# A change to a kernel

A Trainium2 kernel in raw Bass. Each change is traced through the code before it is run; then its result is given, and at the end why.

## The inputs

From the reference program:

~~~python
kernel_name = 'mk_conv_seq_d4_conv_nchw256_r2_3ae6a3'
~~~

The reference program's inputs, by name, type and shape:

~~~text
x: float32 [4, 128, 96, 96]
L0_conv_mag_w: float32 [128, 128]
L0_conv_mag_b: float32 [128]
L0_conv_phase_w: float32 [256, 256]
L0_conv_phase_b: float32 [256]
L0_conv_mag_gamma: float32 [128]
L0_conv_mag_beta: float32 [128]
L0_conv_mag_mean: float32 [128]
L0_conv_mag_var: float32 [128]
L0_conv_phase_gamma: float32 [256]
L0_conv_phase_beta: float32 [256]
L0_conv_phase_mean: float32 [256]
L0_conv_phase_var: float32 [256]
L0_conv_alpha: float32 [1]
L1_conv_cv1_w: float32 [64, 128]
L1_conv_cv1_b: float32 [64]
L1_conv_scale_w: float32 [1, 64, 1, 1]
L1_conv_in_proj_w: float32 [128, 64]
L1_conv_conv_w: float32 [64, 1, 3, 3]
L1_conv_conv_b: float32 [64]
L1_conv_x_proj_w: float32 [4, 10, 64]
L1_conv_dt_w: float32 [4, 64, 8]
L1_conv_dt_b: float32 [4, 64]
L1_conv_A_logs: float32 [256, 1]
L1_conv_Ds: float32 [256]
L1_conv_ln_g: float32 [64]
L1_conv_ln_b: float32 [64]
L1_conv_out_proj_w: float32 [64, 64]
L1_conv_cv2_w: float32 [128, 64]
L1_conv_cv2_b: float32 [128]
L2_conv_cpe1_w: float32 [128, 1, 3, 3]
L2_conv_cpe1_b: float32 [128]
L2_conv_n1_g: float32 [128]
L2_conv_n1_b: float32 [128]
L2_conv_inproj_w: float32 [128, 128]
L2_conv_inproj_b: float32 [128]
L2_conv_actproj_w: float32 [128, 128]
L2_conv_actproj_b: float32 [128]
L2_conv_dwc_w: float32 [128, 1, 3, 3]
L2_conv_dwc_b: float32 [128]
L2_conv_qk_w: float32 [128, 256]
L2_conv_qk_b: float32 [256]
L2_conv_lepe_w: float32 [128, 1, 3, 3]
L2_conv_lepe_b: float32 [128]
L2_conv_outproj_w: float32 [128, 128]
L2_conv_outproj_b: float32 [128]
L2_conv_cpe2_w: float32 [128, 1, 3, 3]
L2_conv_cpe2_b: float32 [128]
L2_conv_n2_g: float32 [128]
L2_conv_n2_b: float32 [128]
L2_conv_fc1_w: float32 [128, 512]
L2_conv_fc1_b: float32 [512]
L2_conv_fc2_w: float32 [512, 128]
L2_conv_fc2_b: float32 [128]
L3_conv_weight: float32 [128, 128, 3, 3]
~~~

## The kernel

This version passes the check below. Parts that the changes do not touch are left out, as marked.

~~~python
from contextlib import ExitStack
import numpy as np
import concourse.bass as bass
from concourse import mybir
F32 = mybir.dt.float32
BF16 = mybir.dt.bfloat16
ACT = mybir.ActivationFunctionType
ALU = mybir.AluOpType
ds = bass.ds
P = 128
CM = 64
ROWS = 8
HALF = ROWS // 2
BANK = 512
CREDIT = 3
HEADS = 8
RANK = 8
EPS = 1e-5
TAPS = [(0, 0), (0, -1), (0, 1), (-1, 0), (1, 0), (-1, -1), (-1, 1), (1, -1), (1, 1)]
TERM_TAPS = (1, 2)
VECTOR_TAPS = (3, 4, 5, 6)
CHAIN = 1 + len(TERM_TAPS) + len(VECTOR_TAPS)
HOST_COLS = ["mag_b", "mag_gamma", "mag_beta", "mag_mean", "mag_var", "ph_b", "ph_gamma", "ph_beta", "ph_mean", "ph_var",
# ... lines 24 to 26 left out
CHIP_COLS = ["fc1_o", "mag_s", "mag_o", "mag_ns", "mag_no", "ph_s", "ph_o", "ph_ns", "ph_no", "nalpha", "xc_b", "z_b",
             "in_o", "act_o", "q_b1", "q_nb", "w3_s", "ksum", "zero", "one", "eps", "tiny", "Dsum", "root", "root2"]
def tap_column(tap):
    return 3 * (tap[0] + 1) + tap[1] + 1
def pipelined(eng, count, stages):
    deepest = max(lag for lag, _ in stages)
    def step(t, parity, whole):
        for lag, stage in stages:
            if whole or 0 <= t - lag < count:
                stage(t - lag, (parity - lag) % 2)
    start = min(deepest + 1, count)
    pairs = (count - 1 - start) // 2
    for t in range(start):
        step(t, t % 2, False)
    if pairs >= 2:
        with eng.Fori(0, pairs, 1) as k:
            for u in range(2):
                step(2 * k + (start + u), (start + u) % 2, True)
        start += 2 * pairs
    for t in range(start, count + deepest):
        step(t, t % 2, False)
def build(nc, t, out):
    B, _, S, _ = t["x"].shape
    NB = S // ROWS
    N = S * S
    BLK = ROWS * S
    HC = HALF * S
    SP = S + 2
    NT = BLK // P
    REGION = max(SP * SP, 25 * BLK // 2)
    QUARTER = BLK // 4
    def done(i, b):
        return i * NB + (b + (1 + CREDIT))
    def steps(i, b, each, step):
        return i * (NB * each) + (b * each + step)
    def landed(i, b, p):
        return i * (8 * NB) + (b * 8 + (16 - 8 * p))
    ctx = ExitStack()
    with ctx:
        def sb(name, shape, dt=F32):
            return ctx.enter_context(nc.sbuf_tensor(name, shape, dt))
        def sem(name):
            return ctx.enter_context(nc.semaphore(name))
        psum = ctx.enter_context(nc.psum_tensor("psum", [P, 8, BANK], F32))
        def pair(bank):
            return psum[:, bank:bank + 2, 0:HC]
        def rows_of(ap):
            return ap.rearrange("p a (r w) -> p a r w", w=S)
        R = [sb(f"region{k}", [P, REGION]) for k in range(4)]
        def padded(k):
            return R[k][:, 0:SP * SP].rearrange("p (h w) -> p h w", w=SP)
        def flat(k, b):
            return R[k][:, ds(BLK * b, BLK)]
        def prow(k, b, dh=0, dw=0, rows=ROWS, skip=0):
            return padded(k)[:, ds(ROWS * b + (1 + dh + skip), rows), 1 + dw:1 + dw + S]
        work = sb("work", [P, 8 * BLK])
        relu_tile = sb("relu_tile", [P, BLK])
        def tile(n):
            return work[:, n * BLK:(n + 1) * BLK]
        def region_tile(k, n):
            return R[k][:, n * BLK:(n + 1) * BLK]
        def halves(ap):
            return ap.rearrange("p (a c) -> p a c", a=2)
        def by_rows(ap):
            return ap.rearrange("p (a r w) -> p a r w", a=2, w=S)
        names = {}
        def mat(name, cols=P, rows=P, dt=F32):
            names[name] = sb("m_" + name, [rows, cols], dt)
            return names[name]
        ident = mat("ident")
# ... lines 97 to 117 left out
        fc2 = mat("fc2", 4 * P)
        w3 = mat("w3", 9 * P, dt=BF16)
        def tapped(i, conv, b):
            return i * (4 * NB) + (b + (convs.index(conv) * NB + 1 + CREDIT))
        def termed(i, conv, b):
            return i * (3 * NB) + (b + (("cpe1", "dwc", "cpe2").index(conv) * NB + 1))
# ... lines 124 to 130 left out
        def col(name, n=0, rows=slice(0, P)):
            return cols[rows, at[name] + n:at[name] + n + 1]
        def tap_weight(conv, tap):
            return col("taps", 9 * convs.index(conv) + tap_column(tap))
        def chain_tap(eng, i, conv, n, k, tile_of):
            def stage(b, p):
                tgt = by_row(tile_of(p))
                eng.wait_ge(tap_done[n - 1], tapped(i, conv, b))
                eng.scalar_tensor_tensor(out=tgt, in0=prow(k, b, *TAPS[n]), scalar=tap_weight(conv, TAPS[n]), in1=tgt,
                                         op0=ALU.mult, op1=ALU.add).then_inc(tap_done[n], 1)
            return stage
        def chain_tile(conv, n, p):
            return region_tile(0, 2 * n + p) if conv == "cpe2" else tile((0, 4, 6)[n] + p)
        block_signals = []
        def signal(name, owner):
            s = sem(name)
            block_signals.append((s, owner))
            return s
# ... lines 149 to 166 left out
        b_act = signal("b_act", "a")
        c_sets = []
        for d in "fr":
            c_sets.append({k: signal(f"c{d}_{k}", o) for k, o in (
                ("dt", "p"), ("B", "p"), ("C", "p"), ("abs", "a"), ("relu", "a"), ("exp", "a"), ("log", "a"), ("step", "v"), ("decay", "a"),
                ("du", "g"), ("bu", "v"), ("h", "v"), ("hc", "v"), ("y", "g")) if d + k != "fy"})
        d_rows = signal("d_rows", "v")
        d_turned = signal("d_turned", "a")
# ... lines 175 to 183 left out
        e1 = {k: signal(f"e1_{k}", o) for k, o in (
            ("conv", "p"), ("t", "v"), ("yc", "p"), ("sq", "a"), ("var", "p"), ("log", "a"), ("rstd", "a"), ("tn", "v"))}
        e2_mm = signal("e2_mm", "p")
        e2_ti = signal("e2_ti", "v")
# ... lines 188 to 246 left out
        def credit(eng, owner):
            for s, o in block_signals:
                if o == owner:
                    eng.sem_inc(s, CREDIT * (4 if s is g_fc1 or s is g_gelu else 1))
            for n, s in enumerate(tap_done):
                if owner == ("a" if n == 0 else "g" if n in TERM_TAPS else "v"):
                    eng.sem_inc(s, CREDIT)
        def all_done(eng, i, *signals):
            eng.wait_ge(ready, 1)
            for s in signals:
                k = 4 if s is g_fc1 or s is g_gelu else 1
                eng.wait_ge(s, i * (NB * k) + (NB + CREDIT) * k)
        L0_ALL = (l0_high, l0_mm, l0_relu, l0_out)
        A_ALL = (a_mm, a_xc, a_act)
        B_ALL = (b_first, b_second, *b_taps, b_mm, b_act)
        C_ALL = [tuple(c.values()) for c in c_sets]
        D_ALL = (d_rows, d_turned, d_yc, d_sq, d_var, d_log, d_rstd, d_norm, d_gate, d_mm, d_out)
# ... lines 264 to 267 left out
        G_ALL = (g_fc1, g_gelu, g_fc2, g_x3, g_sign)
        H_ALL = (h_mm, h_scale)
# ... lines 270 to 301 left out
        for k in range(4):
            lo, hi = P * k + CM * (k % 2), P * k + CM * (k % 2) + CM
            late_loads.append((xp_r[:, lo:hi], t["x_proj"][k, 0:RANK, :]))
            late_loads.append((dt_r[:, lo:hi], t["dt_wT"][k]))
        for sweep in range(2):
            for half in range(2):
                for what in range(2):
                    c0 = P * (2 * sweep + what) + CM * half
                    late_loads.append((bc_r[half:half + 1, c0:c0 + CM],
                                       t["x_proj"][2 * sweep + half, RANK + what:RANK + what + 1, :]))
        def scan_tap(n):
            return (-1, n - 1) if n < 3 else (1, n - 4)
        def by_row(ap):
            return ap.rearrange("p (r w) -> p r w", w=S)
        def is_first(b):
            return isinstance(b, int) and b == 0
        def following(b):
            return b if isinstance(b, int) and b == NB - 1 else b + 1
        def kcs(p):
            return R[3][:, (2 + 2 * p) * BLK:(4 + 2 * p) * BLK].rearrange("p (n c) -> p n c", n=NT)
        def tok_table(p, which):
            v = region_tile(3, 6 + p).rearrange("p (s n j) -> p s n j", s=2, n=NT)[:, which]
            return v.unsqueeze(3).broadcast_to((P, NT, CM, 2))
        def by_pairs(ap):
            return ap.rearrange("p n (j e) -> p n j e", e=2)
        def by_tile(ap):
            return ap.rearrange("p (n c) -> p n c", n=NT)
        def signs():
            return R[1][:, :].bitcast(BF16)[:, 0:SP * SP].rearrange("p (h w) -> p h w", w=SP)
        def pad_rows(k, b, parts, up=0):
            return padded(k)[parts, ds(ROWS * b + (1 - up), ROWS), 1:1 + S].rearrange("p (a r) w -> p a r w", a=2)
        def token_psum(p):
            v = psum[:, 3 * p:3 * p + 3, :].rearrange("p a c -> p (a c)")[:, 0:NT * 2 * P]
            return v.rearrange("p (n c) -> p n c", c=2 * P)
        def quarter(n):
            return R[2][:, n * QUARTER:(n + 1) * QUARTER]
# ... lines 338 to 347 left out
        out_low = R[2][:, 48 * QUARTER:50 * QUARTER]
        def sweep_block(sweep, b):
            return b if sweep == 0 else b * (-1) + (NB - 1)
        block = ctx.enter_context(nc.Block())
        @block.sync
# ... lines 353 to 362 left out
                def load_x(b, p):
                    sp.wait_ge(l0_high, done(i, b - 2))
                    sp.dma_start(x_tile[p], t["x"][ds(i, 1), :, ds(ROWS * b, ROWS), :]
                                 .rearrange("a c h w -> (a c) (h w)")).then_inc(x_in[p], 16)
                def load_tok_table(b, p):
                    sp.wait_ge(f1_kc, done(i, b - 2))
                    sp.wait_ge(f1_ks, done(i, b - 2))
                    sp.dma_start(region_tile(3, 6 + p), t["tab_tok"][ds(b, 1), :, :].rearrange("a p n -> (a p) n"))\
                        .then_inc(f1_tab[p], 16)
                def load_ch_table(b, p):
                    sp.wait_ge(f2_qc, done(i, b - 2))
                    sp.wait_ge(f2_qs, done(i, b - 2))
                    sp.dma_start(R[3][:, 2 * p * BLK:(2 * p + 2) * BLK],
                                 t["tab_ch"][ds(b, 1), :, :].rearrange("a p n -> (a p) n")).then_inc(f2_tab[p], 16)
                def store(b, p):
                    sp.wait_ge(h_scale, done(i, b))
                    sp.dma_start(out[ds(i, 1), :, ds(ROWS * b, ROWS), :].rearrange("a c h w -> (a c) (h w)"),
                                 tile(p)).then_inc(h_store[p], 16)
# ... lines 381 to 390 left out
        def _(g):
            credit(g, "g")
            g.wait_ge(ready, 1)
            with g.Fori(0, B, 1) as i:
                def clear_frame(image, last=1):
                    g.memset(image[:, 0:1, :], 0.0)
                    g.memset(image[:, SP - last:SP, :], 0.0)
                    g.memset(image[:, 1:SP - last, 0:1], 0.0)
                    g.memset(image[:, 1:SP - last, SP - 1:SP], 0.0).then_inc(borders, 1)
# ... lines 400 to 402 left out
                def first_sum(b, p):
                    g.wait_ge(b_first, done(i, b))
                    g.wait_ge(b_second, done(i, b))
                    g.wait_ge(b_taps[3], done(i, b - 2))
                    g.tensor_tensor(tile(4 + p), tile(p), tile(2 + p), ALU.add).then_inc(b_taps[0], 1)
                pipelined(g, NB, [(1, first_sum)])
                for sweep in range(2):
                    c = c_sets[sweep]
                    def du(b, p):
                        g.wait_ge(c["step"], done(i, b))
                        g.wait_ge(c["h"], done(i, b - 2))
                        g.tensor_tensor(tile(2 + p), tile(p), flat(2, sweep_block(sweep, b)), ALU.mult)\
                            .then_inc(c["du"], 1)
                    def add_y(b, p):
                        y = flat(3, sweep_block(sweep, b))
                        g.wait_ge(c["hc"], done(i, b))
                        g.tensor_tensor(y, y, tile(4 + p), ALU.add).then_inc(c["y"], 1)
                    if sweep == 0:
                        pipelined(g, NB, [(0, du)])
                    else:
                        pipelined(g, NB, [(0, du), (1, add_y)])
                def gate(b, p):
                    z = flat(1, b)[0:CM]
                    g.wait_ge(d_norm, done(i, b))
                    g.tensor_tensor(z, tile(2 + p)[0:CM], z, ALU.mult).then_inc(d_gate, 1)
                pipelined(g, NB, [(0, gate)])
                def add_term(conv, n):
                    def stage(b, p):
                        g.wait_ge(term_done[n], termed(i, conv, b))
                        g.wait_ge(tap_done[n - 1], tapped(i, conv, b))
                        g.tensor_tensor(chain_tile(conv, n, p), chain_tile(conv, n - 1, p), chain_tile(conv, n, p),
                                        ALU.add).then_inc(tap_done[n], 1)
                    return stage
# ... lines 436 to 442 left out
                def ksum(b, p):
                    g.wait_ge(ready, 1)
                    g.wait_ge(f1_k, done(i, b))
                    if isinstance(b, int) and b == 0:
                        g.tensor_copy(tile(6), tile(p)).then_inc(f1_ksum, 1)
                    else:
                        g.wait_ge(f1_ksum, done(i, b - 1))
                        g.tensor_tensor(tile(6), tile(6), tile(p), ALU.add).then_inc(f1_ksum, 1)
                pipelined(g, NB, [(3, ksum)])
                def turned(b, p):
                    g.wait_ge(f2_phi, done(i, b))
                    g.wait_ge(f2_tab[p], landed(i, b, p))
                    g.wait_ge(f2_num, done(i, b - 2))
                    g.tensor_tensor(region_tile(3, 4 + p), tile(p), region_tile(3, 2 * p), ALU.mult).then_inc(f2_qc, 1)
                    g.tensor_tensor(region_tile(3, 6 + p), tile(p), region_tile(3, 2 * p + 1), ALU.mult).then_inc(f2_qs, 1)
                def ta(b, p):
                    g.wait_ge(f2_nz, done(i, b))
                    g.wait_ge(f2_lepe, done(i, b))
                    g.tensor_tensor(tile(2 + p), tile(6 + p), tile(2 + p), ALU.add).then_inc(f2_sum, 1)
                    g.wait_ge(f2_sum, done(i, b))
                    g.tensor_tensor(tile(2 + p), tile(2 + p), flat(2, b), ALU.mult).then_inc(f2_ta, 1)
# ... lines 464 to 470 left out
        def _(a):
            credit(a, "a")
            a.wait_ge(setup_loaded, 16 * len(loads))
            a.wait_ge(setup_vec, 2)
            a.activation(col("root"), col("mag_var"), ACT.Sqrt, bias=col("eps"))
            a.activation(col("root2"), col("ph_var"), ACT.Sqrt, bias=col("eps"))
            a.activation(w3[:, :], w3_T, ACT.Sign)
            a.activation(w3_nat, w3_nat, ACT.Abs, accum_out=col("w3_s"))
            a.activation(col("l1_A0"), col("l1_A0"), ACT.Exp)
            a.activation(col("l1_A1"), col("l1_A1"), ACT.Exp).then_inc(setup_act, 1)
            a.wait_ge(ready, 1)
            with a.Fori(0, B, 1) as i:
                def relus(b, p):
                    a.wait_ge(l0_mm, done(i, b))
                    a.wait_ge(l0_out, done(i, b - 2))
                    low = psum[:, 4 + p, 0:QUARTER]
                    a.activation(low_pos[p], low, ACT.Relu, bias=col("mag_o"), scale=col("mag_s"))
                    a.activation(low_neg[p], low, ACT.Relu, bias=col("mag_no"), scale=col("mag_ns"))
                    a.activation(halves(hs_pos[p]), pair(2 * p), ACT.Relu, bias=col("ph_o"), scale=col("ph_s"))
                    a.activation(halves(hs_neg[p]), pair(2 * p), ACT.Relu, bias=col("ph_no"), scale=col("ph_ns"))\
                        .then_inc(l0_relu, 1)
                pipelined(a, NB, [(0, relus)])
                def silu_z(b, p):
                    a.wait_ge(a_mm, done(i, b))
                    a.activation(pad_rows(3, b, slice(CM, P), up=1), rows_of(pair(2 * p))[CM:P], ACT.Identity,
                                 bias=col("xc_b", rows=slice(CM, P)))
                    a.activation(halves(flat(1, b)), pair(4 + 2 * p), ACT.Silu, bias=col("z_b")).then_inc(a_act, 1)
                a.wait_ge(borders, i * 5 + 1)
                pipelined(a, NB, [(0, silu_z)])
                def silu_u(b, p):
                    a.wait_ge(b_mm, done(i, b))
                    a.activation(halves(flat(2, b)[0:CM]), pair(2 * p)[0:CM], ACT.Silu, bias=col("l1_cb", rows=slice(0, CM)))
                    turned = R[2][CM:P, 0:N].rearrange("p (w h) -> p h w", h=S)[:, ds(ROWS * b, ROWS), :]
                    a.activation(turned.rearrange("p (a r) w -> p a r w", a=2), rows_of(pair(2 * p))[CM:P], ACT.Silu,
                                 bias=col("l1_cb", rows=slice(CM, P))).then_inc(b_act, 1)
                def first_terms(b, p):
                    a.wait_ge(a_xc, done(i, following(b)))
                    a.wait_ge(b_taps[0], done(i, b - 2))
                    for n, signal_of in enumerate((b_first, b_second)):
                        a.activation(by_row(tile(2 * n + p)), prow(3, b, *scan_tap(n)), ACT.Copy, scale=col("l1taps", n))\
                            .then_inc(signal_of, 1)
                for p in range(2):
                    a.wait_ge(h_store[p], i * (8 * NB) + 16)
                pipelined(a, NB, [(0, first_terms), (3, silu_u)])
                for sweep in range(2):
                    c = c_sets[sweep]
                    def soft(b, p):
                        a.wait_ge(c["dt"], done(i, b))
                        a.wait_ge(c["decay"], done(i, b - 2))
                        a.wait_ge(c["du"], done(i, b - 2))
                        a.activation(halves(tile(p)), pair(2 * p), ACT.Abs, bias=col(f"l1_dtb{sweep}")).then_inc(c["abs"], 1)
                        a.wait_ge(c["abs"], done(i, b))
                        a.activation(tile(p), tile(p), ACT.Exp, scale=-1.0).then_inc(c["exp"], 1)
                        a.wait_ge(c["exp"], done(i, b))
                        a.activation(tile(p), tile(p), ACT.Ln, bias=col("one")).then_inc(c["log"], 1)
                        a.wait_ge(c["step"], done(i, b - 1))
                        a.activation(halves(relu_tile[:, :]), pair(2 * p), ACT.Relu, bias=col(f"l1_dtb{sweep}"))\
                            .then_inc(c["relu"], 1)
                    def decay(b, p):
                        a.wait_ge(c["step"], done(i, b))
                        a.wait_ge(c["hc" if sweep == 0 else "y"], done(i, b - 2))
                        a.activation(tile(4 + p), tile(p), ACT.Exp, scale=col(f"l1_A{sweep}")).then_inc(c["decay"], 1)
                    a.preload_act_table_set("natural_log_exp_and_others")
                    pipelined(a, NB, [(1, decay), (0, soft)])
                def turned(b, p):
                    a.wait_ge(d_yc, done(i, b - 2))
                    y = R[3][CM:P, 0:N].rearrange("p (w h) -> p h w", h=S)[:, ds(ROWS * b, ROWS), :]
                    a.activation(by_row(tile(4 + p))[CM:P], y, ACT.Copy).then_inc(d_turned, 1)
                def squares(b, p):
                    a.wait_ge(d_yc, done(i, b))
                    a.wait_ge(d_norm, done(i, b - 2))
                    a.activation(halves(tile(p)), pair(2 * p), ACT.Square).then_inc(d_sq, 1)
                def root(b, p):
                    a.wait_ge(d_var, done(i, b))
                    a.activation(halves(tile(p)), pair(4), ACT.Ln, bias=col("eps")).then_inc(d_log, 1)
                    a.wait_ge(d_log, done(i, b))
                    a.activation(tile(p), tile(p), ACT.Exp, scale=-0.5).then_inc(d_rstd, 1)
                a.preload_act_table_set("natural_log_exp_and_others")
                all_done(a, i, c_sets[1]["y"])
                pipelined(a, NB, [(2, root), (0, turned), (1, squares)])
                def first_tap(conv, k, tile_of, free):
                    def stage(b, p):
                        free(b)
                        a.activation(by_row(tile_of(p)), prow(k, b), ACT.Identity, scale=tap_weight(conv, TAPS[0]),
                                     bias=col(conv + "_b")).then_inc(tap_done[0], 1)
                    return stage
                def terms(conv, k, lag, rows, used):
                    def free(b):
                        a.wait_ge(tap_done[1], tapped(i, conv, b - 2))
                        a.wait_ge(rows, done(i, following(b)))
                    return [(lag, first_tap(conv, k, lambda p: chain_tile(conv, 0, p), free))] +\
                        [(lag, term(conv, n, k, used)) for n in TERM_TAPS]
                def term(conv, n, k, used):
                    def stage(b, p):
                        if n == TERM_TAPS[-1]:
                            a.wait_ge(used, done(i, b - 2))
                        else:
                            a.wait_ge(tap_done[n + 1], tapped(i, conv, b - 2))
                        a.activation(by_row(chain_tile(conv, n, p)), prow(k, b, *TAPS[n]), ACT.Copy,
                                     scale=tap_weight(conv, TAPS[n])).then_inc(term_done[n], 1)
                    return stage
                def squares(b, p):
                    a.wait_ge(e1["yc"], done(i, b))
                    a.wait_ge(e1["tn"], done(i, b - 2))
                    a.activation(halves(tile(2 + p)), pair(2 + 2 * p), ACT.Square).then_inc(e1["sq"], 1)
                def root(b, p):
                    a.wait_ge(e1["var"], done(i, b))
                    a.activation(halves(tile(2 + p)), pair(6), ACT.Ln, bias=col("eps")).then_inc(e1["log"], 1)
                    a.wait_ge(e1["log"], done(i, b))
                    a.activation(tile(2 + p), tile(2 + p), ACT.Exp, scale=-0.5).then_inc(e1["rstd"], 1)
                all_done(a, i, d_gate)
                a.preload_act_table_set("natural_log_exp_and_others")
                pipelined(a, NB, terms("cpe1", 0, 0, d_out, e1["t"]) + [(3, squares), (4, root)])
                def silu_act(b, p):
                    a.wait_ge(e2_mm, done(i, b))
                    a.activation(halves(flat(2, b)), pair(2), ACT.Silu, bias=col("act_o")).then_inc(e2_act, 1)
                def silu_v(b, p):
                    a.wait_ge(e2_sum, done(i, b))
                    a.activation(prow(0, b), by_row(tile(2 + p)), ACT.Silu).then_inc(e2_v, 1)
                a.wait_ge(borders, i * 5 + 3)
                pipelined(a, NB, terms("dwc", 3, 3, e2_ti, e2_sum) + [(5, silu_v), (0, silu_act)])
                def stage(b, p):
                    a.wait_ge(e2_v, done(i, b))
                    a.wait_ge(f1_mm, done(i, b - 2))
                    a.activation(by_row(region_tile(3, p)), prow(0, b), ACT.Copy).then_inc(f1_stage, 1)
                def key_exp(b, p):
                    kin = token_psum(p)
                    a.wait_ge(f1_min, done(i, b))
                    a.activation(tile(2 + p), tile(2 + p), ACT.Exp).then_inc(f1_exp, 1)
                    a.wait_ge(f1_mm, done(i, b))
                    a.wait_ge(f1_kv, done(i, b - 2))
                    a.activation(by_tile(tile(4 + p)), kin[:, :, P:2 * P], ACT.Copy).then_inc(f1_vT, 1)
                a.preload_act_table_set("natural_log_exp_and_others")
                pipelined(a, NB, [(0, stage), (2, key_exp)])
                def query_exp(b, p):
                    a.wait_ge(f2_q, done(i, b))
                    a.wait_ge(f2_phi, done(i, b - 2))
                    a.activation(halves(region_tile(3, 8 + p)), pair(0), ACT.Relu, scale=-1.0, bias=col("q_nb"))\
                        .then_inc(f2_min, 1)
                    a.wait_ge(f2_min, done(i, b))
                    a.activation(region_tile(3, 8 + p), region_tile(3, 8 + p), ACT.Exp, scale=-1.0).then_inc(f2_exp, 1)
                def reciprocal(b, p):
                    a.wait_ge(f2_den, done(i, b))
                    a.activation(halves(region_tile(3, 10 + p)), pair(2), ACT.Ln, bias=col("tiny")).then_inc(f2_log, 1)
                    a.wait_ge(f2_log, done(i, b))
                    a.activation(region_tile(3, 10 + p), region_tile(3, 10 + p), ACT.Exp, scale=-1.0).then_inc(f2_z, 1)
# ... lines 617 to 620 left out
                def g_squares(b, p):
                    a.wait_ge(g_yc, done(i, b))
                    a.wait_ge(g_tn, done(i, b - 2))
                    a.activation(halves(tile(2 + p)), pair(2), ACT.Square).then_inc(g_sq, 1)
                def g_root(b, p):
                    a.preload_act_table_set("natural_log_exp_and_others")
                    a.wait_ge(g_var, done(i, b))
                    a.activation(halves(tile(2 + p)), pair(6), ACT.Ln, bias=col("eps")).then_inc(g_log, 1)
                    a.wait_ge(g_log, done(i, b))
                    a.activation(tile(2 + p), tile(2 + p), ACT.Exp, scale=-0.5).then_inc(g_rstd, 1)
                def gelu(j):
                    def stage(b, p):
                        a.wait_ge(g_fc1, steps(i, b, 4, 4 * CREDIT + j + 1))
                        a.activation(halves(tile(4 + j)), pair(0), ACT.Gelu, bias=col("fc1_o", j)).then_inc(g_gelu, 1)
                    return stage
                def sign(b, p):
                    a.wait_ge(g_x3, done(i, b))
                    a.activation(signs()[:, ds(ROWS * b + 1, ROWS), 1:1 + S],
                                 flat(3, b).rearrange("p (r w) -> p r w", w=S), ACT.Sign).then_inc(g_sign, 1)
# ... lines 640 to 643 left out
                def scale_out(b, p):
                    a.wait_ge(h_mm, done(i, b))
                    a.wait_ge(h_store[p], landed(i, b, p))
                    a.activation(halves(tile(p)), pair(2 * p), ACT.Copy, scale=col("w3_s")).then_inc(h_scale, 1)
                pipelined(a, NB, [(0, scale_out)])
        @block.tensor
        def _(pe):
# ... lines 651 to 670 left out
            def product(bank, terms):
                for s in range(2):
                    for n, (weights, moving) in enumerate(terms):
                        last = pe.matmul(psum[:, bank + s, 0:HC], weights[:, :], moving(s),
                                         start=(n == 0), stop=(n == len(terms) - 1))
                return last
            def flat_rows(k, b):
                return lambda s: R[k][:, ds(BLK * b + HC * s, HC)]
            def image_rows(k, b, dh=0, dw=0):
                return lambda s: prow(k, b, dh, dw, rows=HALF, skip=HALF * s)
            def static(ap):
                return lambda s: ap[:, HC * s:HC * (s + 1)]
            def taps(conv, k, b):
                return [(d, image_rows(k, b, *tap)) for d, tap in zip(diag[conv], TAPS[CHAIN:])]
            with pe.Fori(0, B, 1) as i:
                def l0(b, p):
                    pe.wait_ge(l0_high, done(i, b))
                    pe.wait_ge(l0_relu, done(i, b - 2))
                    product(2 * p, [(ph_a, lambda s: high[p][:, 1 + HALF * s:1 + HALF * (s + 1), :]),
                                    (ph_b, lambda s: high[p][:, HALF * s:HALF * (s + 1), :])])
                    pe.matmul(psum[:, 4 + p, 0:QUARTER], magT[:, :], low_wide[p][:, 0::2], start=True, stop=True)\
                        .then_inc(l0_mm, 1)
                pipelined(pe, NB, [(0, l0)])
                def xz(b, p):
                    pe.wait_ge(l0_out, done(i, b))
                    pe.wait_ge(a_xc, done(i, b - 2))
                    pe.wait_ge(a_act, done(i, b - 2))
                    product(2 * p, [(w_xc, image_rows(0, b))])
                    product(4 + 2 * p, [(w_z, image_rows(0, b))]).then_inc(a_mm, 1)
                all_done(pe, i, l0_relu)
                pipelined(pe, NB, [(0, xz)])
                def l1_conv(b, p):
                    pe.wait_ge(b_act, done(i, b - 2))
                    pe.wait_ge(b_taps[3], done(i, b))
                    product(2 * p, [(dwl1, image_rows(3, b, *scan_tap(5))), (same_half, static(tile(6 + p)))])\
                        .then_inc(b_mm, 1)
                pipelined(pe, NB, [(3, l1_conv)])
                for sweep in range(2):
                    c = c_sets[sweep]
                    def dt(b, p):
                        pe.wait_ge(c["step"], done(i, b - 2))
                        product(2 * p, [(w_dt[sweep], flat_rows(2, sweep_block(sweep, b)))]).then_inc(c["dt"], 1)
                    def bc(b, p):
                        if sweep == 1 and is_first(b):
                            pe.wait_ge(c_sets[0]["bu"], done(i, NB - 1))
                            pe.wait_ge(c_sets[0]["hc"], done(i, NB - 1))
                        pe.wait_ge(c["bu"], done(i, b - 1))
                        product(4, [(w_B[sweep], flat_rows(2, sweep_block(sweep, b)))]).then_inc(c["B"], 1)
                        pe.wait_ge(c["hc"], done(i, b - 1))
                        product(6, [(w_C[sweep], flat_rows(2, sweep_block(sweep, b)))]).then_inc(c["C"], 1)
                    all_done(pe, i, b_act if sweep == 0 else c_sets[0]["step"])
                    pipelined(pe, NB, [(0, dt), (2, bc)])
                def yc(b, p):
                    pe.wait_ge(d_norm, done(i, b - 2))
                    pe.wait_ge(d_rows, done(i, b))
                    pe.wait_ge(d_turned, done(i, b))
                    product(2 * p, [(cen64, static(tile(4 + p)))]).then_inc(d_yc, 1)
                def var(b, p):
                    pe.wait_ge(d_sq, done(i, b))
                    pe.wait_ge(d_log, done(i, b - 1))
                    product(4, [(avg128, static(tile(p)))]).then_inc(d_var, 1)
                def l1_out(b, p):
                    pe.wait_ge(d_gate, done(i, b))
                    pe.wait_ge(d_out, done(i, b - 1))
                    product(6, [(w_l1out, flat_rows(1, b))]).then_inc(d_mm, 1)
                pipelined(pe, NB, [(4, l1_out), (2, var), (1, yc)])
                def convolve(b, p):
                    pe.wait_ge(e1["t"], done(i, b - 1))
                    pe.wait_ge(d_out, done(i, following(b)))
                    product(0, taps("cpe1", 0, b)).then_inc(e1["conv"], 1)
                def centre(b, p):
                    pe.wait_ge(e1["t"], done(i, b))
                    pe.wait_ge(e1["tn"], done(i, b - 2))
                    product(2 + 2 * p, [(cen128, image_rows(1, b))]).then_inc(e1["yc"], 1)
                def var(b, p):
                    pe.wait_ge(e1["sq"], done(i, b))
                    pe.wait_ge(e1["log"], done(i, b - 1))
                    product(6, [(avg128, static(tile(2 + p)))]).then_inc(e1["var"], 1)
                all_done(pe, i, d_norm)
                pipelined(pe, NB, [(3, centre), (4, var), (1, convolve)])
                def in_act(b, p):
                    pe.wait_ge(e2_ti, done(i, b - 1))
                    pe.wait_ge(e2_act, done(i, b - 1))
                    product(0, [(w_in, flat_rows(2, b))])
                    product(2, [(w_act, flat_rows(2, b))]).then_inc(e2_mm, 1)
                def dwc(b, p):
                    pe.wait_ge(e2_ti, done(i, following(b)))
                    pe.wait_ge(e2_sum, done(i, b - 2))
                    product(4 + 2 * p, taps("dwc", 3, b)).then_inc(e2_conv, 1)
                all_done(pe, i, e1["tn"])
                pipelined(pe, NB, [(4, dwc), (0, in_act)])
                def keys(b, p):
                    kin = token_psum(p)
                    pe.wait_ge(f1_stage, done(i, b))
                    pe.wait_ge(f1_bias, done(i, b - 2))
                    pe.wait_ge(f1_vT, done(i, b - 2))
                    for n in range(NT):
                        tokens = region_tile(3, p)[:, P * n:P * (n + 1)]
                        pe.matmul(kin[:, n, 0:P], tokens, w_k[:, :], start=True, stop=True)
                        last = pe.transpose(kin[:, n, P:2 * P], tokens, ident[:, :])
                    last.then_inc(f1_mm, 1)
                def kv_sum(b, p):
                    pe.wait_ge(f1_vT, done(i, b))
                    pe.wait_ge(f1_kc, done(i, b))
                    pe.wait_ge(f1_ks, done(i, b))
                    for n in range(NT):
                        first = isinstance(b, int) and b == 0 and n == 0
                        final = isinstance(b, int) and b == NB - 1 and n == NT - 1
                        last = pe.matmul(psum[:, 6, 0:2 * P], tile(4 + p)[:, P * n:P * (n + 1)], kcs(p)[:, n, :],
                                         start=first, stop=final)
                    last.then_inc(f1_kv, 1)
# ... lines 782 to 789 left out
                for n in range(NT):
                    last = pe.matmul(psum[:, 6, 300:301], tile(6)[:, P * n:P * (n + 1)], col("one"),
                                     start=(n == 0), stop=(n == NT - 1))
                last.then_inc(kv_pe, 1)
# ... lines 794 to 799 left out
                def query(b, p):
                    pe.wait_ge(f2_phi, done(i, b - 1))
                    product(0, [(w_q, image_rows(0, b))]).then_inc(f2_q, 1)
                def convolve(b, p):
                    pe.wait_ge(f2_lepe, done(i, b - 1))
                    product(6, taps("lepe", 0, b)).then_inc(f2_conv, 1)
                def attend(b, p):
                    pe.wait_ge(f2_phi, done(i, b))
                    pe.wait_ge(f2_t2, done(i, b - 3))
                    pe.wait_ge(f2_log, done(i, b - 1))
                    product(2, [(kmean, static(tile(p)))]).then_inc(f2_den, 1)
                    pe.wait_ge(f2_qc, done(i, b))
                    pe.wait_ge(f2_qs, done(i, b))
                    pe.wait_ge(f2_nz, done(i, b - 1))
                    product(4, [(kv, static(region_tile(3, 4 + p))), (kv_rot, static(region_tile(3, 6 + p)))])\
                        .then_inc(f2_num, 1)
                def project(b, p):
                    pe.wait_ge(f2_ta, done(i, b))
                    pe.wait_ge(f2_log, done(i, following(following(b))))
                    pe.wait_ge(f2_t2, done(i, b - 1))
                    product(2, [(w_out, static(tile(2 + p)))]).then_inc(f2_out, 1)
                pipelined(pe, NB, [(2, attend), (4, project), (0, query), (1, convolve)])
                def g_centre(b, p):
                    pe.wait_ge(g_t, done(i, b))
                    pe.wait_ge(g_tn, done(i, b - 1))
                    product(2, [(cen128, flat_rows(3, b))]).then_inc(g_yc, 1)
                def g_variance(b, p):
                    pe.wait_ge(g_sq, done(i, b))
                    pe.wait_ge(g_log, done(i, b - 1))
                    product(6, [(avg128, static(tile(2 + p)))]).then_inc(g_var, 1)
                def up(j):
                    def stage(b, p):
                        if j == 0:
                            pe.wait_ge(g_tn, done(i, b))
                        pe.wait_ge(g_gelu, steps(i, b, 4, 4 * CREDIT + j))
                        product(0, [(fc1[:, P * j:P * (j + 1)], flat_rows(2, b))]).then_inc(g_fc1, 1)
                    return stage
                def down(j):
                    def stage(b, p):
                        if j == 0:
                            pe.wait_ge(g_x3, done(i, b - 1))
                        pe.wait_ge(g_gelu, steps(i, b, 4, 4 * CREDIT + j + 1))
                        for s in range(2):
                            last = pe.matmul(psum[:, 4 + s, 0:HC], fc2[:, P * j:P * (j + 1)], static(tile(4 + j))(s),
                                             start=(j == 0), stop=(j == 3))
                        if j == 3:
                            last.then_inc(g_fc2, 1)
                    return stage
                pipelined(pe, NB, [(4, up(0)), (5, down(3)), (4, up(1)), (4, down(0)), (4, up(2)), (4, down(1)),
                                   (3, g_variance), (4, up(3)), (4, down(2)), (2, g_centre)])
                def l3(b, p):
                    pe.wait_ge(g_sign, done(i, following(b)))
                    pe.wait_ge(h_scale, done(i, b - 2))
                    for s in range(2):
                        for n, (dh, dw) in enumerate(TAPS):
                            k = tap_column((dh, dw))
                            last = pe.matmul(psum[:, 2 * p + s, 0:HC], w3[:, P * k:P * (k + 1)],
                                             signs()[:, ds(ROWS * b + (1 + dh + HALF * s), HALF), 1 + dw:1 + dw + S],
                                             start=(n == 0), stop=(n == 8))
                    last.then_inc(h_mm, 1)
# ... lines 860 to 862 left out
        def _(v):
            credit(v, "v")
            count = [0]
            def link(ins):
                count[0] += 1
                ins.then_inc(setup_steps, 1)
                v.wait_ge(setup_steps, count[0])
# ... lines 870 to 874 left out
            v.memset(col("zero"), 0.0)
            v.memset(col("one"), 1.0)
            v.memset(col("tiny"), 1e-6)
            link(v.memset(col("eps"), EPS))
# ... lines 879 to 922 left out
            with v.Fori(0, B, 1) as i:
# ... lines 924 to 953 left out
                    v.wait_ge(l0_join, steps(i, b, 3, 3))
                    v.tensor_tensor(prow(0, b).rearrange("p (r e) w -> p r e w", e=2),
                                    hs_pos[p].rearrange("p (r e w) -> p r e w", e=2, w=S),
                                    out_low.rearrange("p (r w) -> p r w", w=S).unsqueeze(2).broadcast_to((P, HALF, 2, S)),
                                    ALU.add).then_inc(l0_out, 1)
                pipelined(v, NB, [(0, split), (2, join)])
                def xc(b, p):
                    v.wait_ge(a_mm, done(i, b))
                    v.tensor_scalar(pad_rows(3, b, slice(0, CM)), rows_of(pair(2 * p))[0:CM],
                                    col("xc_b", rows=slice(0, CM)), None, ALU.add).then_inc(a_xc, 1)
                pipelined(v, NB, [(0, xc)])
                def scan_tap_stage(n):
                    def stage(b, p):
                        sofar = by_row(tile(4 + p))
                        v.wait_ge(b_taps[n - 2], done(i, b))
                        if n == 4:
                            v.wait_ge(b_mm, done(i, b - 2))
                        v.scalar_tensor_tensor(out=by_row(tile(6 + p)) if n == 4 else sofar, in0=prow(3, b, *scan_tap(n)), scalar=col("l1taps", n), in1=sofar,
                                               op0=ALU.mult, op1=ALU.add).then_inc(b_taps[n - 1], 1)
                    return stage
                pipelined(v, NB, [(2, scan_tap_stage(n)) for n in (2, 3, 4)])
                for sweep in range(2):
                    c = c_sets[sweep]
                    edge = BLK - 1 if sweep == 0 else 0
                    def step_size(b, p):
                        v.wait_ge(c["log"], done(i, b))
                        v.wait_ge(c["relu"], done(i, b))
                        v.tensor_tensor(tile(p), tile(p), relu_tile[:, :], ALU.add).then_inc(c["step"], 1)
                    def input_term(b, p):
                        v.wait_ge(c["du"], done(i, b))
                        v.wait_ge(c["B"], done(i, b))
                        v.tensor_tensor(halves(tile(2 + p)), halves(tile(2 + p)), pair(4), ALU.mult).then_inc(c["bu"], 1)
                    def scan(b, p):
                        v.wait_ge(c["bu"], done(i, b))
                        v.wait_ge(c["decay"], done(i, b))
                        first = isinstance(b, int) and b == 0
                        start = col("zero") if first else tile(7 - p)[:, edge:edge + 1]
                        way = (lambda ap: ap) if sweep == 0 else (lambda ap: ap[:, ::-1])
                        v.tensor_tensor_scan(way(tile(6 + p)), way(tile(4 + p)), way(tile(2 + p)), initial=start,
                                             op0=ALU.mult, op1=ALU.add).then_inc(c["h"], 1)
                    def outputs(b, p):
                        v.wait_ge(c["h"], done(i, b))
                        v.wait_ge(c["C"], done(i, b))
                        y = flat(3, b) if sweep == 0 else tile(4 + p)
                        v.tensor_tensor(halves(y), halves(tile(6 + p)), pair(6), ALU.mult).then_inc(c["hc"], 1)
                    pipelined(v, NB, [(1, step_size), (2, input_term), (2, scan), (2, outputs)])
                def rows(b, p):
                    v.wait_ge(d_yc, done(i, b - 2))
                    v.scalar_tensor_tensor(out=tile(4 + p)[0:CM], in0=flat(2, b)[0:CM], scalar=col("Dsum", rows=slice(0, CM)),
                                           in1=flat(3, b)[0:CM], op0=ALU.mult, op1=ALU.add).then_inc(d_rows, 1)
                def normalise(b, p):
                    v.wait_ge(d_rstd, done(i, b))
                    v.wait_ge(d_gate, done(i, b - 2))
                    v.tensor_tensor(halves(tile(2 + p)), halves(tile(p)), pair(2 * p), ALU.mult).then_inc(d_norm, 1)
                def residual(b, p):
                    v.wait_ge(d_mm, done(i, b))
                    for s in range(2):
                        x = prow(0, b, rows=HALF, skip=HALF * s)
                        last = v.scalar_tensor_tensor(out=x, in0=pair(6)[:, s].rearrange("p (r w) -> p r w", w=S),
                                                      scalar=col("cv2_b"), in1=x, op0=ALU.add, op1=ALU.add)
                    last.then_inc(d_out, 1)
                all_done(v, i, c_sets[1]["y"])
                pipelined(v, NB, [(5, residual), (3, normalise), (0, rows)])
                def add_taps(b, p):
                    v.wait_ge(tap_done[-1], tapped(i, "cpe1", b))
                    v.wait_ge(e1["conv"], done(i, b))
                    v.tensor_tensor(prow(1, b).rearrange("p (a r) w -> p a r w", a=2), by_rows(chain_tile("cpe1", 2, p)),
                                    rows_of(pair(0)), ALU.add).then_inc(e1["t"], 1)
                def normalise(b, p):
                    v.wait_ge(e1["rstd"], done(i, b))
                    v.tensor_tensor(halves(flat(2, b)), halves(tile(2 + p)), pair(2 + 2 * p), ALU.mult)\
                        .then_inc(e1["tn"], 1)
                taps = [chain_tap(v, i, "cpe1", tap, 0, lambda p: chain_tile("cpe1", 2, p)) for tap in VECTOR_TAPS]
                pipelined(v, NB, [(5, normalise), (2, add_taps)] + [(1, tap) for tap in taps])
                def ti(b, p):
                    v.wait_ge(e2_mm, done(i, b))
                    v.tensor_scalar(prow(3, b).rearrange("p (a r) w -> p a r w", a=2), rows_of(pair(0)), col("in_o"),
                                    None, ALU.add).then_inc(e2_ti, 1)
                def add_taps(b, p):
                    v.wait_ge(tap_done[-1], tapped(i, "dwc", b))
                    v.wait_ge(e2_conv, done(i, b))
                    v.wait_ge(e2_v, done(i, b - 2))
                    v.tensor_tensor(halves(tile(2 + p)), halves(chain_tile("dwc", 2, p)), pair(4 + 2 * p), ALU.add)\
                        .then_inc(e2_sum, 1)
                taps = [chain_tap(v, i, "dwc", tap, 3, lambda p: chain_tile("dwc", 2, p)) for tap in VECTOR_TAPS]
                pipelined(v, NB, [(5, add_taps), (4, taps[0]), (1, ti)] + [(4, tap) for tap in taps[1:]])
                def key_in(b, p):
                    v.wait_ge(f1_mm, done(i, b))
                    v.wait_ge(f1_kc, done(i, b - 2))
                    v.wait_ge(f1_ksum, done(i, b - 2))
                    v.wait_ge(f1_ks, done(i, b - 2))
                    v.tensor_tensor(by_tile(tile(p)), token_psum(p)[:, :, 0:P],
                                    kbias[:, :].unsqueeze(1).broadcast_to((P, NT, P)), ALU.add).then_inc(f1_bias, 1)
                    v.wait_ge(f1_bias, done(i, b))
                    if is_first(b):
                        v.wait_ge(e2_v, done(i, NB - 1))
                    v.tensor_scalar(tile(2 + p), tile(p), 0.0, None, ALU.min).then_inc(f1_min, 1)
                def key_phi(b, p):
                    v.wait_ge(f1_exp, done(i, b))
                    v.scalar_tensor_tensor(out=tile(p), in0=tile(p), scalar=1.0, in1=tile(2 + p), op0=ALU.add,
                                           op1=ALU.max).then_inc(f1_k, 1)
                def key_turned(b, p):
                    v.wait_ge(f1_k, done(i, b))
                    v.wait_ge(f1_tab[p], landed(i, b, p))
                    v.wait_ge(f1_kv, done(i, b - 2))
                    for which, given in enumerate((f1_kc, f1_ks)):
                        v.tensor_tensor(by_pairs(kcs(p)[:, :, P * which:P * (which + 1)]), by_pairs(by_tile(tile(p))),
                                        tok_table(p, which), ALU.mult).then_inc(given, 1)
# ... lines 1062 to 1073 left out
                def add_taps(b, p):
                    v.wait_ge(tap_done[-1], tapped(i, "lepe", b))
                    v.wait_ge(f2_conv, done(i, b))
                    v.wait_ge(f2_sum, done(i, b - 2))
                    v.tensor_tensor(halves(tile(6 + p)), halves(tile(4 + p)), pair(6), ALU.add).then_inc(f2_lepe, 1)
                def query_phi(b, p):
                    v.wait_ge(f2_exp, done(i, b))
                    v.wait_ge(f2_den, done(i, b - 2))
                    v.wait_ge(f2_qs, done(i, b - 2))
                    v.scalar_tensor_tensor(out=halves(tile(p)), in0=pair(0), scalar=col("q_b1"),
                                           in1=halves(region_tile(3, 8 + p)), op0=ALU.add, op1=ALU.max).then_inc(f2_phi, 1)
                def attention(b, p):
                    v.wait_ge(f2_num, done(i, b))
                    v.wait_ge(f2_z, done(i, b))
                    v.wait_ge(f2_out, done(i, b - 2))
                    v.tensor_tensor(halves(tile(2 + p)), halves(region_tile(3, 10 + p)), pair(4), ALU.mult)\
                        .then_inc(f2_nz, 1)
                def residual2(b, p):
                    v.wait_ge(f2_out, done(i, b))
                    for s in range(2):
                        x = prow(1, b, rows=HALF, skip=HALF * s)
                        last = v.scalar_tensor_tensor(out=x, in0=pair(2)[:, s].rearrange("p (r w) -> p r w", w=S),
                                                      scalar=col("out_b"), in1=x, op0=ALU.add, op1=ALU.add)
                    last.then_inc(f2_t2, 1)
# ... lines 1098 to 1100 left out
                def tap_7(b, p):
                    acc = by_row(chain_tile("cpe2", 2, p))
                    v.wait_ge(tap_done[-1], tapped(i, "cpe2", b))
                    v.scalar_tensor_tensor(out=acc, in0=prow(1, b, *TAPS[7]), scalar=tap_weight("cpe2", TAPS[7]), in1=acc,
                                           op0=ALU.mult, op1=ALU.add).then_inc(g_tap7, 1)
                def tap_8(b, p):
                    v.wait_ge(g_tap7, done(i, b))
                    v.scalar_tensor_tensor(out=by_row(flat(3, b)), in0=prow(1, b, *TAPS[8]),
                                           scalar=tap_weight("cpe2", TAPS[8]), in1=by_row(chain_tile("cpe2", 2, p)),
                                           op0=ALU.mult, op1=ALU.add).then_inc(g_t, 1)
                def g_normalise(b, p):
                    v.wait_ge(g_rstd, done(i, b))
                    v.tensor_tensor(halves(flat(2, b)), halves(tile(2 + p)), pair(2), ALU.mult).then_inc(g_tn, 1)
                def x3(b, p):
                    v.wait_ge(g_fc2, done(i, b))
                    v.scalar_tensor_tensor(out=halves(flat(3, b)), in0=pair(4), scalar=col("fc2_b"),
                                           in1=halves(flat(3, b)), op0=ALU.add, op1=ALU.add).then_inc(g_x3, 1)
# ... lines 1118 to 1162 left out
    def twice(v):
        return np.concatenate([v, v])
# ... lines 1165 to 1183 left out
def kernel(**inputs):
    import concourse.bacc as bacc
    from concourse.bass_utils import run_bass_kernel_spmd
    arrays = layout(inputs)
    nc = bacc.Bacc("TRN2", target_bir_lowering=False, num_devices=1)
    aps = {k: nc.dram_tensor("in_" + k, v.shape, mybir.dt.from_np(v.dtype), kind="ExternalInput").ap()
           for k, v in arrays.items()}
    out = nc.dram_tensor("out", arrays["x"].shape, F32, kind="ExternalOutput").ap()
    build(nc, aps, out)
    got = run_bass_kernel_spmd(nc, [{"in_" + k: v for k, v in arrays.items()}], core_ids=[0])
    return got.results[0]["out"]
~~~

## The check

Each version is built for the chip and then run in the instruction-level simulator with its race detector on. The run must end, and the outputs must be finite and agree with the reference within bounds. A version can fail by a data race, a semaphore race, a deadlock, NaN or inf, wrong values, a read of memory that it has not written, or a refusal by the build. The simulator fills memory that was never written with NaN and refuses most reads of bytes that still belong to an earlier tile.

## Change 1, to the kernel above

~~~diff
--- before.py
+++ after.py
@@ -531,7 +531,7 @@
                         a.wait_ge(c["hc" if sweep == 0 else "y"], done(i, b - 2))
                         a.activation(tile(4 + p), tile(p), ACT.Exp, scale=col(f"l1_A{sweep}")).then_inc(c["decay"], 1)
                     a.preload_act_table_set("natural_log_exp_and_others")
-                    pipelined(a, NB, [(1, decay), (0, soft)])
+                    pipelined(a, NB, [(2, decay), (0, soft)])
                 def turned(b, p):
                     a.wait_ge(d_yc, done(i, b - 2))
                     y = R[3][CM:P, 0:N].rearrange("p (w h) -> p h w", h=S)[:, ds(ROWS * b, ROWS), :]
@@ -719,7 +719,7 @@
                         pe.wait_ge(c["hc"], done(i, b - 1))
                         product(6, [(w_C[sweep], flat_rows(2, sweep_block(sweep, b)))]).then_inc(c["C"], 1)
                     all_done(pe, i, b_act if sweep == 0 else c_sets[0]["step"])
-                    pipelined(pe, NB, [(0, dt), (2, bc)])
+                    pipelined(pe, NB, [(0, dt), (3, bc)])
                 def yc(b, p):
                     pe.wait_ge(d_norm, done(i, b - 2))
                     pe.wait_ge(d_rows, done(i, b))
@@ -996,7 +996,7 @@
                         v.wait_ge(c["C"], done(i, b))
                         y = flat(3, b) if sweep == 0 else tile(4 + p)
                         v.tensor_tensor(halves(y), halves(tile(6 + p)), pair(6), ALU.mult).then_inc(c["hc"], 1)
-                    pipelined(v, NB, [(1, step_size), (2, input_term), (2, scan), (2, outputs)])
+                    pipelined(v, NB, [(1, step_size), (3, input_term), (3, scan), (3, outputs)])
                 def rows(b, p):
                     v.wait_ge(d_yc, done(i, b - 2))
                     v.scalar_tensor_tensor(out=tile(4 + p)[0:CM], in0=flat(2, b)[0:CM], scalar=col("Dsum", rows=slice(0, CM)),
~~~

### Trace

1. The diff, hunk by hunk.
 - ACT: `decay` goes from lag 1 to lag 2 beside `soft` at lag 0. It touches `tile(p)`, `tile(4+p)` and the semaphores step, hc/y, decay.
 - PE: `bc` goes from lag 2 to lag 3. It touches banks 4-5 and 6-7, B, C, bu, hc.
 - DVE: `input_term`, `scan`, `outputs` go from lag 2 to lag 3. They touch `tile(2+p)`, `tile(4+p)`, `tile(6+p)`, banks 4-7, du, bu, h, hc. `step_size` stays at lag 1. Both sweeps run this code.

2. Can the queues block each other? At trip t ACT issues decay(t-2), then soft(t), which waits for decay(t-2), du(t-2) and, before Relu, step(t-1). du(t-2) needs `c["h"], done(i, b - 2)`, which is h(t-4), from DVE trip t-1. That trip starts with step(t-2), fed by soft(t-2). DVE trip t needs soft(t-1), and for scan(t-3) decay(t-3), issued in ACT trip t-1. Every need points to an earlier trip.

3. PE trip t: dt(t) waits for step(t-2), from DVE trip t-1; bc(t-3) waits for bu(t-4) and hc(t-4), also from DVE trip t-1. Input_term(t-3) in DVE trip t receives B(t-3). First trips: dt(0), dt(1), dt(2) precede bc(0), and dt(2) needs step(0), made in DVE trip 1 without bc. No cycle.

4. GpSimd in sweep 1 issues du(t), then add_y(t-1), which waits for hc(t-1) from DVE trip t+2. That trip needs soft(t+1), hence du(t-1), and scan(t-1), hence du(t-1) and decay(t-1). decay(t-1) waits for y(t-3), issued in GpSimd trip t-2. All are earlier, so the drain ends too.

5. Slot reuse inside one sweep. `tile(p)`: soft(b) waits for decay(b-2) and du(b-2), the cross-engine readers. `tile(2+p)`: du(b) waits for h(b-2). `tile(4+p)`: decay(b) waits for hc(b-2) or y(b-2). Banks 0-3: dt(b) waits for step(b-2), which follows relu(b-2). Banks 4-5 and 6-7 wait for bu(b-1) and hc(b-1). `relu_tile`: Relu waits for step(b-1). All are by value and do not depend on lag.

6. The border between sweeps is different: sweep 1 has its own semaphores, and its waits at b-2 for b = 0, 1 want i*NB+2 and i*NB+3, met by the credits and earlier images. They say nothing about sweep 0. NB is `S // ROWS`; `NT = BLK // P` with whole 128-column tiles makes S a multiple of 16 and NB even. So sweep 0's block NB-2 uses `tile(0)` and NB-1 uses `tile(1)`. GpSimd's du for these reads `tile(p)`; sweep 1's soft(0) and soft(1) overwrite them with Abs.

7. Does du0(NB-2) finish before soft1(0)? Abs waits for dt1(0). PE reaches it after bc0(NB-1), which waited for hc0(NB-2). That implies bu0(NB-2), hence du0(NB-2). Closed for `tile(0)`.

8. Does du0(NB-1) finish before Abs of soft1(1) writes `tile(1)`? Before the change, ACT trip 1 of sweep 1 began with decay1(0), whose `a.wait_ge(c["step"], done(i, b))` waited for step1(0). DVE issues step1(0) only after its sweep 0 drain, where input_term0(NB-1) waited for du0(NB-1). That ordered the read before the write. With lag 2, trip 1 holds only soft1(1); decay1(0) comes in trip 2, after the overwrite.

9. Other possible orders for step 8:
 - soft1(0) ends with a wait for step1(-1), a credit value.
 - soft1(1) waits for dt1(1), decay1(-1), du1(-1); the last two are credit values.
 - dt1(1) waits for step1(-1), after `all_done(... c_sets[0]["step"])` and bc0(NB-1). These give step0(NB-1) and hc0(NB-2), and du0(NB-1) merely starts after step0(NB-1).
 - bc1(0), which waits for bu0(NB-1), is now at PE trip 3, after dt1(1); it was behind dt1(1) before as well.
 - ACT's own decay0(NB-1) gives step0(NB-1) and hc0(NB-3).
 - The wait for step1(0) inside soft1(1) stands before Relu, after Abs, Exp and Ln have written `tile(1)`.
 Nothing orders the GpSimd read of `tile(1)` against the ACT write. The Trainium skill's overview states that the engines run in parallel and synchronize only through semaphores.

10. Remaining borders: decay1(0) writes `tile(4)` after step1(0), so after sweep 0's DVE drain; du1(0) likewise. bc1(0) keeps its explicit bu0 and hc0 waits. Stage D starts behind `all_done(a, i, c_sets[1]["y"])`. Into sweep 0, dt waits for all of b_act. These hold.

11. Forecast: no deadlock appears, and in-sweep reuse holds. The missing order at the sweep border, du0(NB-1) reading `tile(1)` against Abs of soft1(1), exists in every image. Real timing might let the multiply finish first, leaving values right, but the race detector should report the unordered pair.

Verdict before the run: it fails with a data race (chance of passing: 8 in 100).

### Result

The version failed with a data race.

~~~text
RaceCondition: Single-core race (core 0)
WRITE(work) without proper synchronization with prior op READ(work) which is Pool instruction #33, but this WRITE is only synchronized with Pool instructions through #32.
Prior Instruction I-479 :  PL TensorTensor wait:S[cf_h]>=R[Pool_tmp_405] out=[dt.float32@work_set+2304:[[6144, 128], [1, 768]]] in=[dt.float32@work_set+768:[[6144, 128], [1, 768]], dt.float32@region2_set+8448:[[9604, 128], [1, 768]]] op=AluOpType.mult  update:S[cf_du]++1
Current Instruction I-1536 : ACT Activation wait:S[cr_du]>=R[Activation_tmp_1256] out=[dt.float32@work_set+768:[[6144, 128], [1, 768]]] in=[dt.float32@psum_set+1024:[[4096, 128], [512, 2], [1, 384]], dt.float32@cols_set+12:[[111, 128], [1, 1]], 1, 0] func=ActivationFunctionType.Abs  update:S[cr_abs]++1
~~~

## Trying a fix

Steps 8 and 9 found it: Pool I-479 is sweep 0's last du (block 11, region2 offset 8448) reading `tile(1)`; ACT I-1536 is soft1(1)'s Abs at offset 768. Moving `decay` to lag 2 removed the order. A direct cross-sweep wait keeps the new lags.

~~~diff
--- before.py
+++ after.py
@@ -519,4 +519,7 @@
                         a.wait_ge(c["decay"], done(i, b - 2))
                         a.wait_ge(c["du"], done(i, b - 2))
+                        if sweep == 1 and isinstance(b, int) and b == 1:
+                            a.wait_ge(c_sets[0]["decay"], done(i, NB - 1))
+                            a.wait_ge(c_sets[0]["du"], done(i, NB - 1))
                         a.activation(halves(tile(p)), pair(2 * p), ACT.Abs, bias=col(f"l1_dtb{sweep}")).then_inc(c["abs"], 1)
                         a.wait_ge(c["abs"], done(i, b))
~~~

Before Abs of soft1(1), ACT now waits for both sweep 0 readers of `tile(1)`: Pool's du0(NB-1) and its own decay0(NB-1). Block 1 is a plain integer in the peeled trips, so the test holds there only. Both counts, i*NB + NB + 3, come from sweep 0 work that needs nothing of sweep 1, so no cycle arises. The remaining risk is another border race hidden behind this one; the other tiles and banks printed appear ordered. Chance of passing: 90 in 100.

The patched version passed the check.

The run confirms that the reported race is gone with all the new lags kept; the patched version was not run on a chip. The `du` wait cures the fault. "both sweep 0 readers" is too few: `step_size` and `soft` also read `tile(1)`, earlier. The `du` wait could also stand on PE before dt1(1).

## Why change 1 failed

The deciding rule is in the code's waits: a wait on sweep 1's semaphores at b - 2 is met by credits or earlier images for the first two blocks, so it orders nothing of sweep 0. Before the change, block 1 was protected only through `decay` of block 0 and its wait for sweep 1's first step. The Trainium skill's overview says engines synchronize only through semaphores and calls unsynced access a real hazard, so a chip is exposed too, depending on timing (not run).

The trace in hindsight. The forecast was right. Steps 8 and 9 decided it: they named the read, the write and the lost wait between them, which the message does not name. Two statements are not exact, and neither touches the forecast. Step 2's "Every need points to an earlier trip" fails for the Relu's wait for step(t-1), which DVE makes in trip t; no cycle follows, because `step_size` comes first in that trip and needs only soft(t-1). Soft's wait for decay(t-2) is also met within ACT's trip t, where `decay` stands first. Step 5 calls decay a cross-engine reader of `tile(p)`, but decay runs on ACT like soft; of the two, only du is on another engine. The offsets agree with step 6: S = 96 and NB = 12 is even, so block 11 uses `tile(1)`. The "through #32" wording agrees with step 7, where block 10's `du` is ordered. The no-deadlock finding of steps 2 to 4 is supported by the patched version, which keeps the new lags and ran to its end.

To carry over. When a pipeline lag changes in a loop nest whose sweeps use separate semaphores, check at the sweep border which stage's wait ordered the old sweep's last readers before the new sweep's first writes, since credits and earlier images satisfy the b - 2 waits there.
